# A change to a kernel

A Trainium2 kernel in Tile. Each change is traced through the code before it is run; then its result is given, and at the end why.

## The inputs

From the reference program:

~~~python
kernel_name = 'mk_adaln_d1_jaxref_r4_683526'
_drawn_inputs = setup_inputs
def setup_inputs(seed: int=0):
    np.random.seed(seed)
    _w = jnp.asarray
    def _L0_attn_setup():
        import jax, jax.numpy as jnp
        import numpy as np
        import math
        B, T, E = (1, 512, 256)
        H = 16
        D = E // H
        L = 64
        key = jax.random.key(seed)
        ks = jax.random.split(key, 7)
        s = lambda fan: 1.0 / math.sqrt(fan)
        return {'hidden_states': jax.random.normal(ks[0], (B, T, E), dtype=jnp.float32), 'Wq': jax.random.normal(ks[1], (E, E), dtype=jnp.float32) * s(E), 'Wk_down': jax.random.normal(ks[2], (L, E), dtype=jnp.float32) * s(E), 'Wv_down': jax.random.normal(ks[3], (L, E), dtype=jnp.float32) * s(E), 'q_to_latent': jax.random.normal(ks[4], (H, D, L), dtype=jnp.float32) * s(D), 'v_up': jax.random.normal(ks[5], (H, L, D), dtype=jnp.float32) * s(L), 'Wout': jax.random.normal(ks[6], (E, E), dtype=jnp.float32) * s(E)}
    _L0_attn_in = _L0_attn_setup()
    def _L0_ffn_setup():
        import jax, jax.numpy as jnp
        import numpy as np
        import math
        E = 16
        TOP_K = 2
        D = 256
        F = 1024
        SH = 512
        key = jax.random.key(seed)
        ks = jax.random.split(key, 10)
        s = lambda k, shape, fan: jax.random.normal(k, shape, jnp.float32) / np.sqrt(fan)
        return {'x': jax.random.normal(ks[0], (32, 64, D), jnp.float32), 'gate_w': s(ks[1], (E, D), D), 'up_w': s(ks[2], (E, F, D), D), 'up_b': s(ks[3], (E, F), D), 'gw': s(ks[4], (E, F, D), D), 'gb': s(ks[5], (E, F), D), 'down_w': s(ks[6], (E, D, F), F), 'down_b': s(ks[7], (E, D), F), 'sh_gate_w': s(ks[8], (SH, D), D), 'sh_up_w': s(ks[9], (SH, D), D), 'sh_down_w': s(jax.random.fold_in(key, 11), (D, SH), SH)}
    _L0_ffn_in = _L0_ffn_setup()
    _L0_c = _w((lambda *s: np.random.randn(*s).astype(np.float32) * 0.05)(8, 256))
    _L0_wmod = _w((lambda *s: np.random.randn(*s).astype(np.float32) * 0.05)(256, 6 * 256) * 256 ** (-0.5))
    _d = {'L0_attn_hidden_states': _L0_attn_in['hidden_states'], 'L0_attn_Wq': _L0_attn_in['Wq'], 'L0_attn_Wk_down': _L0_attn_in['Wk_down'], 'L0_attn_Wv_down': _L0_attn_in['Wv_down'], 'L0_attn_q_to_latent': _L0_attn_in['q_to_latent'], 'L0_attn_v_up': _L0_attn_in['v_up'], 'L0_attn_Wout': _L0_attn_in['Wout'], 'L0_ffn_gate_w': _L0_ffn_in['gate_w'], 'L0_ffn_up_w': _L0_ffn_in['up_w'], 'L0_ffn_up_b': _L0_ffn_in['up_b'], 'L0_ffn_gw': _L0_ffn_in['gw'], 'L0_ffn_gb': _L0_ffn_in['gb'], 'L0_ffn_down_w': _L0_ffn_in['down_w'], 'L0_ffn_down_b': _L0_ffn_in['down_b'], 'L0_ffn_sh_gate_w': _L0_ffn_in['sh_gate_w'], 'L0_ffn_sh_up_w': _L0_ffn_in['sh_up_w'], 'L0_ffn_sh_down_w': _L0_ffn_in['sh_down_w'], 'L0_c': _L0_c, 'L0_wmod': _L0_wmod}
    _x0 = _d['L0_attn_hidden_states']
    _d['L0_attn_hidden_states'] = jax.random.normal(jax.random.fold_in(jax.random.key(seed), 1), (8, 512, 256), dtype=_x0.dtype)
    del _x0
    return _d
def setup_inputs(seed=0):
    import zlib
    import numpy as np
    out = dict(_drawn_inputs(seed))
    spreads = {}
    factors = {'L0_ffn_up_b': 5.241, 'L0_ffn_gb': 5.091, 'L0_ffn_down_b': 6.25}
    for name, (base, spread) in spreads.items():
        noise = np.random.default_rng([zlib.crc32(name.encode()), seed]).standard_normal(out[name].shape)
        drawn = base * np.exp(spread * noise) if base else spread * noise
        out[name] = jnp.asarray(drawn.astype(out[name].dtype))
    for name, factor in factors.items():
        out[name] = (out[name] * factor).astype(out[name].dtype)
    return out
~~~

## The kernel

This version passes the check below. Parts that the changes do not touch are left out, as marked.

~~~python
from collections import deque
from contextlib import ExitStack
import numpy as np
import concourse.bass as bass
import concourse.tile as tile
from concourse import mybir
from concourse._compat import with_exitstack
from concourse.masks import make_identity
F32 = mybir.dt.float32
BF16 = mybir.dt.bfloat16
I32 = mybir.dt.int32
AF = mybir.ActivationFunctionType
ALU = mybir.AluOpType
AX = mybir.AxisListType
PSUM = bass.MemoryType.PSUM
DRAM = bass.MemoryType.DRAM
P = 128
B, T, D = 8, 512, 256
H, DH, L = 16, 16, 64
HS = 32
NG = 4
TT = T // P
NT = B * TT
KC = D // P
E, FF, CAP, SH = 16, 1024, 512, 512
NF = FF // P
NS = SH // P
NJ = CAP // P
HC, HF = CAP // 2, FF // 2
LAST = [0, 1, 2, 4, 5, 6, 3, 7]
ROW = D + E + D
PER_BIT = 1.0
EARLY = 2
SHARE = [(0, 0, 0, 0), *[(0, 1, 1, 1)] * 6, (2, 3, 3, 4)]
EPS = 1e-5
SCALE = 1.0 / 8.0
# ... lines 37 to 39 left out
EXP_C = [1.9875691500e-4, 1.3981999507e-3, 8.3334519073e-3, 4.1665795894e-2, 1.6666665459e-1, 5.0000001201e-1]
ROUND = 12582912.0
@with_exitstack
def block_kernel(ctx: ExitStack, tc: tile.TileContext, a: dict, out: bass.AP):
    nc = tc.nc
    const = ctx.enter_context(tc.tile_pool(name="const", bufs=1))
    dram = ctx.enter_context(tc.tile_pool(name="dram", bufs=1, space=DRAM))
    psum = ExitStack()
    ps = psum.enter_context(tc.tile_pool(name="ps", bufs=2, space=PSUM))
    ctx.enter_context(tc.manual_schedule())
    def bank(name):
        return ps.tile([P, T], F32, name=name, tag="m")
    def bank_s(name):
        return ps.tile([P, T], F32, name=name, tag="s", bufs=3)
    def bank_t(name):
        return ps.tile([P, T], F32, name=name, tag="t", bufs=3)
    rows_d = dram.tile([B * T, ROW], F32, name="rows_d")
    mod_d = dram.tile([B, 4 * D], F32, name="mod_d")
# ... lines 58 to 60 left out
    ident = const.tile([P, P], F32, name="ident")
    same = const.tile([P, P], F32, name="same")
    prior = const.tile([P, P], F32, name="prior")
    causal = const.tile([P, T], F32, name="causal")
    iota = const.tile([P, P], F32, name="iota")
    iota_j = const.tile([P, NJ], F32, name="iota_j")
    tok = const.tile([P, NT, 2], F32, name="tok")
    strip_one = const.tile([P, 1], F32, name="strip_one")
    strip_rest = const.tile([P, 1], F32, name="strip_rest")
    neg_half = const.tile([P, TT], F32, name="neg_half")
    saT = const.tile([P, KC, B], F32, name="saT")
    caT = const.tile([P, KC, B], F32, name="caT")
    mv = const.tile([P, NT, 2], F32, name="mv")
    rstd = const.tile([P, NT], F32, name="rstd")
    mv2 = const.tile([P, NT, 2], F32, name="mv2")
    rstd2 = const.tile([P, NT], F32, name="rstd2")
    sbT = const.tile([P, KC, B], F32, name="sbT")
    cbT = const.tile([P, KC, B], F32, name="cbT")
    scores = const.tile([P, TT, B, E], F32, name="scores")
    pos_lo = const.tile([P, E, NT], F32, name="pos_lo")
    pos_hi = const.tile([P, E, NT], F32, name="pos_hi")
    ffn = ExitStack()
    h2p = ffn.enter_context(tc.tile_pool(name="h2p", bufs=1, side="right"))
    fp = ffn.enter_context(tc.tile_pool(name="ffp", bufs=1, side="right"))
    x_all = h2p.tile([P, NT, D], F32, name="x_all")
    h2T = h2p.tile([P, KC, B * T], F32, name="h2T")
    wgate = h2p.tile([P, KC, E], F32, name="wgate")
    shg = h2p.tile([P, KC, SH], F32, name="shg")
    shu = h2p.tile([P, KC, SH], F32, name="shu")
    shd = h2p.tile([P, NS, D], F32, name="shd")
    att = ExitStack()
    wp = att.enter_context(tc.tile_pool(name="attw", bufs=1))
    ap = att.enter_context(tc.tile_pool(name="att", bufs=2))
    def load_x(b):
        nc.sync.dma_start(x_all[:, b * TT : (b + 1) * TT, :], x_v[:, b * TT : (b + 1) * TT, :])
    cT = wp.tile([P, KC, B], F32, name="cT")
# ... lines 97 to 100 left out
    wmod0 = wp.tile([P, KC, 512], F32, name="wmod0")
    nc.sync.dma_start(wmod0, wmod_v[:, :, 0:512])
    wkv = wp.tile([P, KC, 2 * L], F32, name="wkv")
    nc.sync.dma_start(wkv, a["wkv"].rearrange("(k p) n -> p k n", p=P))
    wq = wp.tile([P, KC, H * DH], F32, name="wq")
    nc.sync.dma_start(wq, a["wq"].rearrange("(k p) n -> p k n", p=P))
    wlat = wp.tile([P, H * DH], F32, name="wlat")
    nc.sync.dma_start(wlat, a["wlat"])
    wmod1 = fp.tile([P, 2, KC, 512], F32, name="wmod1", tag="mid")
# ... lines 110 to 112 left out
    wout = wp.tile([P, KC, D], F32, name="wout")
# ... lines 114 to 120 left out
    mx = [wp.tile([P, TT, P], F32, name=f"mx{i}", tag=f"mx{i}") for i in range(2)]
    for m in mx:
        nc.gpsimd.memset(m, 0.0)
    q_strips = [wp.tile([P, T], F32, name=f"q{k}", tag=f"q{k}") for k in range(4)]
    k_strips = [wp.tile([P, T], F32, name=f"k{k}", tag=f"k{k}") for k in range(4)]
    for t in q_strips:
        nc.gpsimd.memset(t, 0.0)
    v = wp.tile([P, TT, H, HS], F32, name="v")
# ... lines 129 to 140 left out
    def stats(n, dst):
        st = ap.tile([P, 6], F32, name="st", tag="st", bufs=2)
        nc.vector.bn_stats(st, x_all[:, n, :])
        nc.vector.bn_aggr(dst[:, n, :], st)
    def inv_std(b, dst, src):
        n = slice(b * TT, (b + 1) * TT)
        nc.vector.tensor_scalar_add(dst[:, n], src[:, n, 1], EPS)
        nc.gpsimd.tensor_tensor(dst[:, n], dst[:, n], neg_half, ALU.pow)
    warm = ap.tile([P, T], F32, name="oT", tag="oT")
    nc.vector.memset(warm, 0.0)
    for _ in range(5):
# ... lines 152 to 155 left out
    sc = wp.tile([P, KC, B], F32, name="sc")
# ... lines 157 to 175 left out
    mod_sb = wp.tile([B, 4 * D], F32, name="mod_sb")
    def modulate(n):
        pm = bank("pm")[0:B, :]
        for k in range(KC):
            nc.tensor.matmul(pm, lhsT=sc[:, k, :], rhs=wmod1[:, n, k, :], start=(k == 0), stop=(k == KC - 1))
        nc.vector.tensor_copy(mod_sb[:, n * 512 : (n + 1) * 512], pm)
    def modulate_t():
        pmT = bank("pmT2")[:, 0 : 2 * KC * B].rearrange("p (m b) -> p m b", b=B)
        for m in range(2 * KC):
            n, c = divmod(m, KC)
            o = (1 - n) * D + c * P
            for k in range(KC):
                nc.tensor.matmul(
                    pmT[:, m, :],
                    lhsT=wmod1[:, n, k, o : o + P],
# ... lines 191 to 196 left out
    def gate(o):
        g = mod_sb[:, o : o + D]
        sign = wp.tile([B, D], F32, name="sign")
        nc.gpsimd.tensor_scalar(sign, g, 0.0, 2.0, ALU.is_ge, ALU.mult)
        nc.gpsimd.tensor_scalar_add(sign, sign, -1.0)
        nc.gpsimd.tensor_tensor(g, g, sign, ALU.mult)
        nc.gpsimd.tensor_scalar_max(g, g, 0.25)
        nc.gpsimd.tensor_tensor(g, g, sign, ALU.mult)
    def put_gates():
        nc.gpsimd.tensor_scalar_add(mod_sb[:, 2 * D : 3 * D], mod_sb[:, 2 * D : 3 * D], 1.0)
        nc.sync.dma_start(mod_d[:, :], mod_sb)
    later = []
    def flush():
        while later:
            later.pop()()
    class Shared:
        def __init__(self, b, early):
            self.b, self.early = b, early
        def begin(self):
            self.mid = fp.tile([P, NS, T], F32, name="mid", tag="mid")
            self.gb = fp.tile([P, D], F32, name="gb", tag="gb")
            nc.sync.dma_start(self.gb, mod_d[self.b, 3 * D : 4 * D].partition_broadcast(P))
        def product(self, ps, w, f):
            for c in range(KC):
                nc.tensor.matmul(
                    ps,
                    lhsT=w[:, c, f * P : (f + 1) * P],
                    rhs=h2T[:, c, self.b * T : (self.b + 1) * T],
                    start=(c == 0),
                    stop=(c == KC - 1),
                )
        def gate(self, f):
            if f == 0:
                flush()
                self.begin()
            if self.early:
                pg = bank("pg2")
            else:
                pg = bank_s("pg2")
            self.product(pg, shg, f)
            self.sg = fp.tile([P, T], F32, name="sg2", tag="sg2", bufs=2)
            if self.early:
                nc.scalar.activation(self.sg, pg, AF.Tanh, scale=0.5)
                nc.vector.scalar_tensor_tensor(self.sg, self.sg, 1.0, pg, ALU.add, ALU.mult)
            else:
                nc.scalar.activation(self.sg, pg, AF.Silu)
        def up(self, f):
            mid, sg = self.mid[:, f, :], self.sg
            if self.early:
                pu = bank("pu2")
                self.product(pu, shu, f)
                nc.vector.scalar_tensor_tensor(mid, sg, 0.5, pu, ALU.mult, ALU.mult)
            else:
                pu = bank_t("pu2")
                self.product(pu, shu, f)
                flush()
                later.append(lambda: nc.vector.tensor_tensor(mid, pu, sg, ALU.mult))
        def down(self, i):
            flush()
            i2, ii = divmod(i, 2)
            if ii == 0:
                self.py = bank("py2").rearrange("p (i d) -> p i d", d=D)
            for f in range(NS):
                nc.tensor.matmul(
                    self.py[:, ii, :],
                    lhsT=self.mid[:, f, i * P : (i + 1) * P],
                    rhs=shd[:, f, :],
                    start=(f == 0),
                    stop=(f == NS - 1),
                )
            if ii == 1:
                if self.early:
                    self.put(self.py, i2)
                else:
                    later.append(lambda py=self.py: self.put(py, i2))
        def put(self, py, i2):
            ysb = fp.tile([P, 2, D], F32, name="ysb", tag="ysb", bufs=2)
            nc.vector.tensor_tensor(ysb, py, self.gb.unsqueeze(1).to_broadcast([P, 2, D]), ALU.mult)
            n = self.b * TT + 2 * i2
            nc.gpsimd.tensor_tensor(ysb, ysb, x_all[:, n : n + 2, :], ALU.add)
            nc.sync.dma_start(out_v[:, n : n + 2, :], ysb)
        def units(self):
            for f in range(NS):
                yield 1.75, lambda f=f: self.gate(f)
                yield 1.75, lambda f=f: self.up(f)
            for i in range(TT):
                yield 1.75, lambda i=i: self.down(i)
    class Second:
        def __init__(self, b):
            self.b = b
            self.n = slice(b * TT, (b + 1) * TT)
        def fetch(self):
            b = self.b
            self.mod = fp.tile([P, 2 * D], F32, name="mod2", tag="mod2")
            nc.sync.dma_start(self.mod, mod_d[b, D : 3 * D].partition_broadcast(P))
            nc.sync.dma_start(
                rows_v[:, self.n, D + E : ROW],
                mod_d[b, 3 * D : 4 * D].partition_broadcast(TT).partition_broadcast(P),
            )
        def norm(self, i):
            if i == 0:
                self.row = fp.tile([P, TT, D], F32, name="row", tag="row")
            n = self.b * TT + i
            nc.vector.tensor_scalar(
                self.row[:, i, :], x_all[:, n, :], mv2[:, n, 0:1], rstd2[:, n : n + 1], ALU.subtract, ALU.mult
            )
        def turn(self, c):
            b = self.b
            pt = bank("pt2")
            for i in range(TT):
                nc.tensor.transpose(pt[:, i * P : (i + 1) * P], self.row[:, i, c * P : (c + 1) * P], ident)
            nc.scalar.activation(
                h2T[:, c, b * T : (b + 1) * T], pt, AF.Identity, bias=sbT[:, c, b : b + 1], scale=cbT[:, c, b : b + 1]
            )
        def routed(self, i):
            row = self.row[:, i, :]
            nc.gpsimd.tensor_tensor(row, row, self.mod[:, D : 2 * D], ALU.mult)
            nc.gpsimd.tensor_tensor(row, row, self.mod[:, 0:D], ALU.add)
            if i == TT - 1:
                nc.sync.dma_start(rows_v[:, self.n, 0:D], self.row)
        def score(self):
            n0 = self.b * TT
            pz = bank("pz")[:, 0 : TT * E].rearrange("p (i e) -> p i e", e=E)
            for i in range(TT):
                for c in range(KC):
                    nc.tensor.matmul(
                        pz[:, i, :],
                        lhsT=h2T[:, c, (n0 + i) * P : (n0 + i + 1) * P],
                        rhs=wgate[:, c, :],
                        start=(c == 0),
                        stop=(c == KC - 1),
                    )
            nc.vector.tensor_scalar(scores[:, :, self.b, :], pz, 87.0, -87.0, ALU.min, ALU.max)
    def sigmoid(b0, nb):
        z = scores[:, :, b0 : b0 + nb, :].rearrange("p i b e -> p i (b e)")
        def t(name, dt=F32):
            return fp.tile([P, TT, 2 * E], dt, name=name, tag=name)[:, :, 0 : nb * E]
        k, two_k, r, p = t("sk"), t("s2k", I32), t("sr"), t("sp")
        nc.vector.tensor_scalar(k, z, -LOG2E, ROUND + 127.0, ALU.mult, ALU.add)
        nc.vector.tensor_single_scalar(two_k, k.bitcast(I32), 23, op=ALU.logical_shift_left)
        nc.vector.tensor_scalar_add(k, k, -(ROUND + 127.0))
        nc.vector.scalar_tensor_tensor(r, k, LN2_HI, z, ALU.mult, ALU.add)
        yield
        nc.vector.scalar_tensor_tensor(r, k, LN2_LO, r, ALU.mult, ALU.add)
        nc.vector.tensor_scalar_mul(p, r, -EXP_C[0])
        for i, c in enumerate([*EXP_C[1:], 1.0]):
            nc.vector.scalar_tensor_tensor(p, p, -c if i % 2 else c, r, ALU.add, ALU.mult)
            if i % 4 == 1:
                yield
        nc.vector.scalar_tensor_tensor(p, p, 1.0, two_k.bitcast(F32), ALU.add, ALU.mult)
        nc.vector.tensor_scalar_add(p, p, 1.0)
        nc.vector.reciprocal(z, p)
        for b in range(b0, b0 + nb):
            nc.sync.dma_start(rows_v[:, b * TT : (b + 1) * TT, D : D + E], scores[:, :, b, :])
        yield
    class Row:
        def __init__(self, b):
            self.b = b
        def xn(self, i):
            if i == 0:
                self.x = ap.tile([P, TT, D], F32, name="xn", bufs=1)
            n = self.b * TT + i
            eng = nc.vector if self.b == 0 else nc.gpsimd
            eng.tensor_scalar(
                self.x[:, i, :], x_all[:, n, :], mv[:, n, 0:1], rstd[:, n : n + 1], ALU.subtract, ALU.mult
            )
        def turn_h(self, c):
            if c == 0:
                self.hT = ap.tile([P, KC, T], F32, name="hT", bufs=1)
            pt = bank("pt")
            for i in range(TT):
                nc.tensor.transpose(pt[:, i * P : (i + 1) * P], self.x[:, i, c * P : (c + 1) * P], ident)
            nc.scalar.activation(
                self.hT[:, c, :], pt, AF.Identity, bias=saT[:, c, self.b : self.b + 1], scale=caT[:, c, self.b : self.b + 1]
            )
        def latents(self):
            self.lat = ap.tile([P, T], F32, name="lat", bufs=1)
            pl = bank("pl")
            for c in range(KC):
                nc.tensor.matmul(pl, lhsT=wkv[:, c, :], rhs=self.hT[:, c, :], start=(c == 0), stop=(c == KC - 1))
            nc.scalar.copy(self.lat, pl)
        def value(self, i2):
            pv = bank("pv").rearrange("p (i h w) -> p i h w", h=H, w=DH)
            for ii in range(2):
                i = 2 * i2 + ii
                nc.tensor.matmul(
                    pv[:, ii, :, :].rearrange("p h w -> p (h w)"),
                    lhsT=self.lat[L : 2 * L, i * P : (i + 1) * P],
                    rhs=wlat[L : 2 * L, :],
                    start=True,
                    stop=True,
                )
            for ii in range(2):
                nc.scalar.copy(v[:, 2 * i2 + ii, :, 0:DH], pv[:, ii, :, :])
        def load_ga(self):
            self.ga = ap.tile([P, D], F32, name="ga", bufs=1)
            nc.sync.dma_start(self.ga, mod_d[self.b, 0:D].partition_broadcast(P))
            self.wo = ap.tile([P, KC, D], F32, name="wo", bufs=1)
        def gated(self, c):
            nc.gpsimd.tensor_tensor(self.wo[:, c, :], wout[:, c, :], self.ga, ALU.mult)
        def turn_heads(self, c):
            if c == 0:
                self.hdT = ap.tile([P, KC, T], F32, name="hdT", bufs=1)
            pt = bank("pht")
            for i in range(TT):
                nc.tensor.transpose(pt[:, i * P : (i + 1) * P], self.heads[:, i, c * P : (c + 1) * P], ident)
            nc.scalar.copy(self.hdT[:, c, :], pt)
        def residual(self, i2):
            py = bank("py").rearrange("p (i d) -> p i d", d=D)
            for ii in range(2):
                i = 2 * i2 + ii
                for c in range(KC):
                    nc.tensor.matmul(
                        py[:, ii, :],
                        lhsT=self.hdT[:, c, i * P : (i + 1) * P],
                        rhs=self.wo[:, c, :],
                        start=(c == 0),
                        stop=(c == KC - 1),
                    )
            n = self.b * TT + 2 * i2
            nc.vector.tensor_tensor(x_all[:, n : n + 2, :], py, x_all[:, n : n + 2, :], ALU.add)
    rows = [Row(b) for b in range(B)]
    class Step:
        def __init__(self, n):
            self.n = n
            self.b, self.g = divmod(n, NG)
            self.r = rows[self.b]
            self.m = mx[n % len(mx)]
            self.q, self.k = q_strips[n % 4], k_strips[n % 4]
        def strip(self, j):
            return slice(j * HS, (j + 1) * HS)
        def spread(self, rows, name, strips):
            t = ap.tile([P, T], F32, name=name, tag="heads8", bufs=2)
            nc.scalar.copy(t, rows)
            for g in range(2):
                eng = nc.scalar if self.n == 0 and name == "k8" else nc.sync
                eng.dma_start(strips[(self.n + g) % 4][0:P:2, :], t[g * P // 2 : (g + 1) * P // 2, :])
        def query(self):
            pq = bank("pq")
            for c in range(KC):
                nc.tensor.matmul(
                    pq,
                    lhsT=wq[:, c, self.g * P // 2 : (self.g + 2) * P // 2],
                    rhs=self.r.hT[:, c, :],
                    start=(c == 0),
                    stop=(c == KC - 1),
                )
            self.spread(pq, "q8", q_strips)
        def key(self):
            pk = bank("pk")
            nc.tensor.matmul(
                pk, lhsT=wlat[0:L, self.g * P // 2 : (self.g + 2) * P // 2], rhs=self.r.lat[0:L, :], start=True, stop=True
            )
            self.spread(pk, "k8", k_strips)
        def scores(self, j, i):
            n = (i + 1) * P
            sc_ps = bank_t("sc_ps") if self.n == 0 and j % 2 else bank_s("sc_ps")
            k = self.strip(j)
            nc.tensor.matmul(sc_ps[:, 0:n], lhsT=self.q[k, i * P : (i + 1) * P], rhs=self.k[k, 0:n], start=True, stop=True)
            return sc_ps
        def maxima(self, sc_ps, j, i):
            n = (i + 1) * P
            o = j * HS + 1
            nc.vector.tensor_tensor_reduce(
# ... lines 461 to 465 left out
                ALU.add,
                ALU.max,
                self.m[:, i, o : o + 1],
            )
        def fold(self):
            pt = bank_s("pmx")
            for i in range(TT):
                nc.tensor.transpose(pt[:, i * P : (i + 1) * P], self.m[:, i, :], ident)
            nc.vector.scalar_tensor_tensor(self.q, self.q, strip_rest[:, 0:1], pt, ALU.mult, ALU.subtract)
        def scores_t(self, j, c):
            n = T - c * P
            st_ps = bank_t("st_ps")
            k = self.strip(j)
            nc.tensor.matmul(
                st_ps[:, 0:n], lhsT=self.k[k, c * P : (c + 1) * P], rhs=self.q[k, c * P : T], start=True, stop=True
            )
            return st_ps
        def exps(self, st_ps, j, c):
# ... lines 484 to 486 left out
            if j == 0:
                self.p[c] = ap.tile([P, NG, n], F32, name=f"p{c}", tag=f"p{c}", bufs=1)
# ... lines 489 to 500 left out
        def context(self, cs):
# ... lines 502 to 512 left out
            if cs[-1] == TT - 1:
                self.oT = ap.tile([P, T], F32, name="oT")
                nc.scalar.copy(self.oT, self.po)
        def divide(self):
            if self.g == 0:
                self.r.heads = ap.tile([P, TT, D], F32, name="heads", bufs=1)
# ... lines 519 to 524 left out
            rec = ap.tile([P, TT, NG, 1], F32, name="rec")
# ... lines 526 to 531 left out
            )
    steps = [Step(n) for n in range(B * NG)]
    seconds = [Second(b) for b in range(B)]
    shared = deque()
    SLOTS = 2 * TT + 1
    def plan(n):
        b, g = divmod(n, NG)
        todo = []
        def add(slot, us, fn):
            todo.append((slot, us, fn))
        if n < 0:
            for k in range(2):
                add(6 + k, 1.7, lambda k=k: modulate(k))
            return todo
        if n == 0:
            add(1, 1.8, modulate_t)
# ... lines 548 to 550 left out
        if n == 2:
            add(0, 0.0, lambda: gate(0))
            add(4, 0.0, lambda: gate(3 * D))
            add(8, 0.0, put_gates)
        if g == (1 if b > 0 else 2) and b + 1 < B:
            for c in range(KC):
                add(0, 0.5, lambda c=c: rows[b + 1].turn_h(c))
            add(0, 1.7, rows[b + 1].latents)
        if n + 2 < len(steps) and n % 2 == 0:
            add(0, 1.7, steps[n + 2].query)
            if g > 0:
                add(0, 0.9, steps[n + 2].key)
            else:
                add(1, 1.8, lambda: (steps[n + 2].key(), rows[b].value(0)))
                add(1, 0.9, lambda: rows[b].value(1))
        if g == 0 and b > 0:
            for c in range(KC):
                add(4, 0.5, lambda c=c: rows[b - 1].turn_heads(c))
            add(5, 0.0, seconds[b - 1].fetch)
        if g == 1 and b > 0:
            for i2 in range(TT // 2):
                add(0, 1.7, lambda i2=i2: rows[b - 1].residual(i2))
        if g == (0 if b > 0 else 1) and b + 1 < B:
            for i in range(TT):
                add(1 + i if b > 0 else 2 * i, 0.0, lambda i=i: rows[b + 1].xn(i))
        if g == 2 and b > 0:
            for i in range(TT):
                add(i, 0.0, lambda i=i: stats((b - 1) * TT + i, mv2))
                add(i + 4, 0.0, lambda i=i: seconds[b - 1].norm(i))
            add(3, 0.0, lambda: inv_std(b - 1, rstd2, mv2))
        if g == 3 and b > 0:
            for c in range(KC):
                add(0, 0.5, lambda c=c: seconds[b - 1].turn(c))
            add(2, 1.8, seconds[b - 1].score)
            for i in range(TT):
                add(2 + 2 * i, 0.0, lambda i=i: seconds[b - 1].routed(i))
        if g == 3:
            add(4, 0.0, rows[b].load_ga)
        if g == 3 and b + 2 < B:
            for i in range(TT):
                add(2 * i + 1, 0.0, lambda i=i: stats((b + 2) * TT + i, mv))
        if g == 0 and b > 0:
            for c in range(KC):
                add(5 + 2 * c, 0.0, lambda c=c: rows[b - 1].gated(c))
        if g == 3 and b + 2 < B:
            add(8, 0.0, lambda: inv_std(b + 2, rstd, mv))
        if g == 0 and b % 2 == 1 and b > 1:
            s = sigmoid(b - 3, 2)
            for i in range(4):
                add(2 * i + 1, 0.0, lambda: next(s))
        if g == 3 and 0 < b <= EARLY:
            shared.extend(Shared(b - 1, True).units())
        for _ in range(SHARE[b][g]):
            if shared:
                add(2, *shared.popleft())
        return todo
    DVE_US = (1.65, 1.65, 1.39, 1.39, 1.12, 1.12, 0.85, 0.85)
    OWN_US = (0.5, 3.0, 1.1, 1.5, 0.9, 0.7, 0.7, 0.5, 0.5)
    def laid_out(todo):
        slots = [[] for _ in range(SLOTS)]
# ... lines 611 to 613 left out
        for k in range(SLOTS):
            room.append(total * sum(due[: k + 1]) / sum(due) - sum(OWN_US[: k + 1]))
        for s, us, fn in todo:
            if us == 0.0:
                slots[s].append(fn)
        for s, us, fn in todo:
            if us > 0.0:
                floor = max(floor, s)
                while floor < SLOTS - 1 and done + us / 2 > room[floor]:
                    floor += 1
                slots[floor].append(fn)
                done += us
        return slots
    for i in range(TT):
        rows[0].xn(i)
    for c in range(KC):
        rows[0].turn_h(c)
    rows[0].latents()
    steps[0].query()
    steps[0].key()
    for b in range(2, B):
        load_x(b)
    nc.sync.dma_start(wgate, a["wgate"].rearrange("(k p) n -> p k n", p=P))
    nc.sync.dma_start(shg, a["shg"].rearrange("(k p) n -> p k n", p=P))
    nc.sync.dma_start(shu, a["shu"].rearrange("(k p) n -> p k n", p=P))
    nc.sync.dma_start(shd, a["shd"].rearrange("(k p) n -> p k n", p=P))
    late = deque()
    for n in range(-1, len(steps)):
        last = steps[n - 1] if n > 0 else None
        now = steps[n] if n >= 0 else None
        nxt = steps[n + 1] if n + 1 < len(steps) else None
        slots = laid_out(plan(n))
        def fill(k):
            for fn in slots[k]:
                fn()
        fill(0)
        if now is not None:
# ... lines 651 to 653 left out
        for k in range(2 * TT):
            c, half = divmod(k, 2)
            for jj in range(2):
                if nxt is not None:
                    j = 2 * (1 - half) + jj
                    nxt.maxima(nxt.scores(j, TT - 1 - c), j, TT - 1 - c)
                if now is not None:
                    j = 2 * half + jj
                    now.exps(now.scores_t(j, c), j, c)
            if last is not None and k == 0:
                last.context([2, 3])
            if last is not None and k == 2:
                last.divide()
            fill(k + 1)
    for b in range(EARLY, B):
        late.extend(fn for _, fn in Shared(b, False).units())
    def work(k=1):
        for _ in range(k):
            if late:
                late.popleft()()
    z = seconds[B - 1]
    z.fetch()
    tail = [
        lambda: steps[-1].context(list(range(TT))),
        steps[-1].divide,
        *[lambda c=c: rows[B - 1].gated(c) for c in range(KC)],
        *[lambda c=c: rows[B - 1].turn_heads(c) for c in range(KC)],
        *[lambda i2=i2: rows[B - 1].residual(i2) for i2 in range(TT // 2)],
        *[lambda i=i: stats((B - 1) * TT + i, mv2) for i in range(TT)],
        lambda: inv_std(B - 1, rstd2, mv2),
        *[lambda i=i: z.norm(i) for i in range(TT)],
        *[lambda c=c: z.turn(c) for c in range(KC)],
        z.score,
    ]
    for fn in tail:
        fn()
        work()
    for i in range(TT):
        z.routed(i)
    for _ in sigmoid(B - 2, 2):
        pass
    flush()
    att.close()
    ew = ctx.enter_context(tc.tile_pool(name="ew", bufs=2))
    ub = const.tile([P, E, NF], F32, name="ub")
    nc.sync.dma_start(ub, a["ub"])
    gbias = const.tile([P, E, NF], F32, name="gbias")
    nc.sync.dma_start(gbias, a["gb"])
    def load(e):
        gu = ew.tile([P, 2, KC, FF], F32, name="gu")
        nc.sync.dma_start(gu[:, 0], a["gw"][e].rearrange("(k p) f -> p k f", p=P))
        nc.sync.dma_start(gu[:, 1], a["up"][e].rearrange("(k p) f -> p k f", p=P))
        dw = ew.tile([P, NF, D], F32, name="dw")
        nc.sync.dma_start(dw, a["dw"][e].rearrange("(k p) n -> p k n", p=P))
        db = ew.tile([P, D], F32, name="db")
        nc.sync.dma_start(db, a["db"][e].partition_broadcast(P))
        return gu, dw, db
    weights = {e: load(e) for e in range(2)}
    with tc.tile_pool(name="srch", bufs=2) as sp, tc.tile_pool(name="srch1", bufs=1) as s1:
        def rowwise(t):
            return t.rearrange("p i b e -> p i (b e)")
        s2 = s1.tile([P, T], F32, name="s2")
# ... lines 716 to 719 left out
        cand = s1.tile([P, 1], I32, name="cand")
        nc.vector.memset(cand, 1 << 29)
        th = cand.bitcast(F32)
        mask = s1.tile([P, T], F32, name="mask")
        def count(op, out, dst):
            nc.vector.tensor_scalar(dst, s2, th[:, 0:1], None, op, ALU.add, accum_out=out)
        owed = 0.0
        for bit in range(29, -1, -1):
            part = sp.tile([P, 1], F32, name="part")
# ... lines 729 to 732 left out
            drop = sp.tile([P, 1], I32, name="drop")
# ... lines 734 to 741 left out
        gt = s1.tile([P, T], F32, name="gt")
        eq = s1.tile([P, T], F32, name="eq")
        parts = s1.tile([P, 2], F32, name="parts")
# ... lines 745 to 750 left out
        at = s1.tile([P, 3], F32, name="at")
# ... lines 752 to 754 left out
        one = s1.tile([P, 1], F32, name="one")
        nc.vector.memset(one, 1.0)
        for k, m in enumerate((gt, eq)):
            run = s1.tile([P, T], F32, name="run")
# ... lines 759 to 767 left out
        def placed(t):
            return t.rearrange("p e (b i) -> p i b e", i=TT)
        less = s1.tile([P, TT, B, E], I32, name="less")
# ... lines 771 to 777 left out
    with ExitStack() as s:
        fx = s.enter_context(tc.tile_pool(name="fx", bufs=2))
        QT = NT // 4
        class Fetch:
            def __init__(self, e):
                self.e = e
                self.at_q = fx.tile([P, NT, P], BF16, name="at_q")
                self.at_j = fx.tile([P, NT, NJ], F32, name="at_j")
                self.num = fx.tile([P, NT, 2, NJ], BF16, name="num")
            def hot(self, k):
                e = self.e
                n = slice(k * QT, (k + 1) * QT)
                nc.vector.tensor_tensor(
                    self.at_q[:, n, :],
                    pos_lo[:, e, n].unsqueeze(2).to_broadcast([P, QT, P]),
                    iota.unsqueeze(1).to_broadcast([P, QT, P]),
                    ALU.is_equal,
                )
            def numbers(self):
                nc.vector.tensor_tensor(
                    self.at_j,
                    pos_hi[:, self.e, :].unsqueeze(2).to_broadcast([P, NT, NJ]),
                    iota_j.unsqueeze(1).to_broadcast([P, NT, NJ]),
                    ALU.is_equal,
                )
                for k in range(2):
                    nc.vector.tensor_tensor(
                        self.num[:, :, k, :], self.at_j, tok[:, :, k : k + 1].to_broadcast([P, NT, NJ]), ALU.mult
                    )
            def index(self):
# ... lines 808 to 816 left out
                part = fx.tile([P, 2, NJ], F32, name="part2")
                nc.vector.tensor_copy(part, pi)
                self.idx = fx.tile([P, NJ], I32, name="idx", bufs=4)
# ... lines 820 to 822 left out
            def gather(self):
                self.rows = fx.tile([P, NJ, ROW], F32, name="rows", bufs=3)
                for j in range(NJ):
                    nc.gpsimd.indirect_dma_start(
                        out=self.rows[:, j, :],
                        out_offset=None,
                        in_=rows_d[:, :],
                        in_offset=bass.IndirectOffsetOnAxis(ap=self.idx[:, j : j + 1], axis=0),
                    )
            def turn(self):
                self.xT = ep.tile([P, KC, CAP], F32, name="xT")
                for c in range(KC):
                    pt = bank("pxt")
                    for j in range(NJ):
                        nc.tensor.transpose(pt[:, j * P : (j + 1) * P], self.rows[:, j, c * P : (c + 1) * P], ident)
                    nc.scalar.copy(self.xT[:, c, :], pt)
            def sums(self):
                b11, b12 = (self.xT[:, 0, j * HC : (j + 1) * HC] for j in range(2))
                b21, b22 = (self.xT[:, 1, j * HC : (j + 1) * HC] for j in range(2))
                self.t = ep.tile([P, 4, HC], F32, name="xsum")
                t1, t2, t3, t4 = (self.t[:, k, :] for k in range(4))
                nc.vector.tensor_tensor(t1, b12, b11, ALU.subtract)
                nc.vector.tensor_tensor(t3, b22, b12, ALU.subtract)
                nc.vector.tensor_tensor(t2, b22, t1, ALU.subtract)
                nc.vector.tensor_tensor(t4, b21, t2, ALU.subtract)
        def weight_sums(gu):
            t = wx.tile([P, 4, 2, HF], F32, name="wsum")
            s1, s2, s3, s4 = (t[:, k] for k in range(4))
            a11, a21 = (gu[:, :, 0, i * HF : (i + 1) * HF] for i in range(2))
            a12, a22 = (gu[:, :, 1, i * HF : (i + 1) * HF] for i in range(2))
            todo = [(s1, a21, a22, ALU.add), (s3, a11, a21, ALU.subtract), (s2, s1, a11, ALU.subtract), (s4, a12, s2, ALU.subtract)]
            return t, [lambda o=o, x=x, y=y, op=op: nc.gpsimd.tensor_tensor(o, x, y, op) for o, x, y, op in todo]
        class Unit:
            def __init__(self, e, k, f):
                self.e, self.k, self.f = e, k, f
            def product(self, q, w, x, start=False):
                nc.tensor.matmul(self.u[:, q, :], lhsT=w, rhs=x, start=start, stop=True, skip_group_check=not start)
            def first(self, gu, ws, t):
                k, f = self.k, self.f
                lo, hi = slice(f * P, (f + 1) * P), slice(HF + f * P, HF + (f + 1) * P)
                self.a11, self.a12, self.a22 = gu[:, k, 0, lo], gu[:, k, 1, lo], gu[:, k, 1, hi]
                self.s = [ws[:, n, k, lo] for n in range(4)]
                self.x, self.t = t.xT, t.t
                self.u = ps.tile([P, 4, HC], F32, name="eu", tag="u", bufs=3)
                self.product(3, self.s[1], self.t[:, 1, :], start=True)
                self.product(2, self.s[2], self.t[:, 2, :])
                self.product(1, self.s[0], self.t[:, 0, :], start=True)
                self.product(0, self.a11, self.x[:, 0, 0:HC])
            def sums(self):
                u = self.u
                c2, c0, c3 = (ep.tile([P, HC], F32, name=f"c{n}") for n in (2, 0, 3))
                nc.scalar.copy(c2, u[:, 2, :])
                nc.scalar.copy(c0, u[:, 0, :])
                nc.vector.tensor_tensor(c3, u[:, 3, :], c0, ALU.add)
                nc.vector.tensor_tensor(
                    u[:, 1:3, :], u[:, 1:3, :], c3.unsqueeze(1).to_broadcast([P, 2, HC]), ALU.add
                )
                nc.vector.tensor_tensor(u[:, 3, :], u[:, 1, :], c2, ALU.add)
            def second(self):
                self.product(1, self.s[3], self.x[:, 1, HC:CAP])
                self.product(0, self.a12, self.x[:, 1, 0:HC])
                self.product(2, self.a22, self.t[:, 3, :])
            def blocks(self):
                for i in range(2):
                    yield self.f + i * NF // 2, self.u[:, 2 * i : 2 * i + 2, :].rearrange("p j n -> p (j n)")
        def gated(e, f, pg):
            sg = ep.tile([P, CAP], F32, name="esg", bufs=4)
            nc.scalar.activation(sg, pg, AF.Silu, bias=gbias[:, e, f : f + 1])
            return sg
        def scaled(e, f, pu, sg, mid):
            nc.vector.scalar_tensor_tensor(mid[:, f, :], pu, ub[:, e, f : f + 1], sg, ALU.add, ALU.mult)
        def up_gate(e, gu, f, xT, mid):
            u = ps.tile([P, 4, HC], F32, name="eu", tag="u", bufs=3)
# ... lines 896 to 906 left out
        class Down:
            def __init__(self, e, w, j2, t, mid):
                self.e, self.dw, self.db, self.j2, self.t, self.mid = e, w[1], w[2], j2, t, mid
                self.todo = deque((jj, n) for jj in range(2) for n in range(NF))
# ... lines 911 to 923 left out
            def rows(self):
                e, j2, t, py = self.e, self.j2, self.t, self.py
                eo = ep.tile([P, 2, D], F32, name="eo", bufs=4)
# ... lines 927 to 957 left out
        ps = s.enter_context(tc.tile_pool(name="pse", bufs=2, space=PSUM))
        wx = s.enter_context(tc.tile_pool(name="wx", bufs=2))
        ep = s.enter_context(tc.tile_pool(name="ex", bufs=2))
        fetches[0].turn()
        ws = None
        for e in range(E):
# ... lines 964 to 985 left out
            mid = ep.tile([P, NF, CAP], F32, name="emid", bufs=1)
            def after(k):
                for fn in parts[k]:
                    fn()
            def turn():
                if e + 1 < E:
                    fetches[e + 1].turn()
                    fetches[e + 1].sums()
            def unit(e, n):
                f, k = divmod(n, 2)
                return Unit(e, k, f)
# ... lines 997 to 1033 left out
def kernel(**inputs):
# ... lines 1035 to 1062 left out
    for name, v in laid.items():
        v = np.ascontiguousarray(v)
        arrays[f"in_{name}"] = v
        args[name] = nc.dram_tensor(f"in_{name}", v.shape, mybir.dt.from_np(v.dtype), kind="ExternalInput").ap()
    out = nc.dram_tensor("out_0", (B * T, D), F32, kind="ExternalOutput").ap()
# ... lines 1068 to 1072 left out
~~~

## The check

Each version is built for the chip and then run in the instruction-level simulator with its race detector on. The run must end, and the outputs must be finite and agree with the reference within bounds. A version can fail by a data race, a semaphore race, a deadlock, NaN or inf, wrong values, a read of memory that it has not written, or a refusal by the build. The simulator fills memory that was never written with NaN and refuses most reads of bytes that still belong to an earlier tile. Tile gives a tile its slot at its first write; tiles of one tag take their slots in the order in which the code first writes them, while other ready work may be reordered; a deadlock over slots is found when the kernel is built.

## Change 1, to the kernel above

~~~diff
--- before.py
+++ after.py
@@ -216,47 +216,49 @@
             self.mid = fp.tile([P, NS, T], F32, name="mid", tag="mid")
             self.gb = fp.tile([P, D], F32, name="gb", tag="gb")
             nc.sync.dma_start(self.gb, mod_d[self.b, 3 * D : 4 * D].partition_broadcast(P))
-        def product(self, ps, w, f):
-            for c in range(KC):
-                nc.tensor.matmul(
-                    ps,
-                    lhsT=w[:, c, f * P : (f + 1) * P],
-                    rhs=h2T[:, c, self.b * T : (self.b + 1) * T],
-                    start=(c == 0),
-                    stop=(c == KC - 1),
-                )
-        def gate(self, f):
-            if f == 0:
-                flush()
-                self.begin()
-            if self.early:
-                pg = bank("pg2")
-            else:
-                pg = bank_s("pg2")
-            self.product(pg, shg, f)
+        def product(self, ps, w, f, c):
+            nc.tensor.matmul(
+                ps,
+                lhsT=w[:, c, f * P : (f + 1) * P],
+                rhs=h2T[:, c, self.b * T : (self.b + 1) * T],
+                start=(c == 0),
+                stop=(c == KC - 1),
+            )
+        def gate(self, f, c):
+            if c == 0:
+                if f == 0:
+                    flush()
+                    self.begin()
+                self.pg = bank("pg2") if self.early else bank_s("pg2")
+            self.product(self.pg, shg, f, c)
+            if c < KC - 1:
+                return
+            pg = self.pg
             self.sg = fp.tile([P, T], F32, name="sg2", tag="sg2", bufs=2)
             if self.early:
                 nc.scalar.activation(self.sg, pg, AF.Tanh, scale=0.5)
                 nc.vector.scalar_tensor_tensor(self.sg, self.sg, 1.0, pg, ALU.add, ALU.mult)
             else:
                 nc.scalar.activation(self.sg, pg, AF.Silu)
-        def up(self, f):
-            mid, sg = self.mid[:, f, :], self.sg
+        def up(self, f, c):
+            if c == 0:
+                self.pu = bank("pu2") if self.early else bank_t("pu2")
+            self.product(self.pu, shu, f, c)
+            if c < KC - 1:
+                return
+            mid, sg, pu = self.mid[:, f, :], self.sg, self.pu
             if self.early:
-                pu = bank("pu2")
-                self.product(pu, shu, f)
                 nc.vector.scalar_tensor_tensor(mid, sg, 0.5, pu, ALU.mult, ALU.mult)
             else:
-                pu = bank_t("pu2")
-                self.product(pu, shu, f)
                 flush()
                 later.append(lambda: nc.vector.tensor_tensor(mid, pu, sg, ALU.mult))
-        def down(self, i):
-            flush()
+        def down(self, i, h):
             i2, ii = divmod(i, 2)
-            if ii == 0:
-                self.py = bank("py2").rearrange("p (i d) -> p i d", d=D)
-            for f in range(NS):
+            if h == 0:
+                flush()
+                if ii == 0:
+                    self.py = bank("py2").rearrange("p (i d) -> p i d", d=D)
+            for f in range(h * NS // 2, (h + 1) * NS // 2):
                 nc.tensor.matmul(
                     self.py[:, ii, :],
                     lhsT=self.mid[:, f, i * P : (i + 1) * P],
@@ -264,7 +266,7 @@
                     start=(f == 0),
                     stop=(f == NS - 1),
                 )
-            if ii == 1:
+            if ii == 1 and h == 1:
                 if self.early:
                     self.put(self.py, i2)
                 else:
@@ -277,10 +279,13 @@
             nc.sync.dma_start(out_v[:, n : n + 2, :], ysb)
         def units(self):
             for f in range(NS):
-                yield 1.75, lambda f=f: self.gate(f)
-                yield 1.75, lambda f=f: self.up(f)
-            for i in range(TT):
-                yield 1.75, lambda i=i: self.down(i)
+                for c in range(KC):
+                    yield c == 0, lambda f=f, c=c: self.gate(f, c)
+                for c in range(KC):
+                    yield c == 0, lambda f=f, c=c: self.up(f, c)
+            for i in range(TT):
+                for h in range(2):
+                    yield i % 2 == 0 or h == 0, lambda i=i, h=h: self.down(i, h)
     class Second:
         def __init__(self, b):
             self.b = b
@@ -314,19 +319,21 @@
             nc.gpsimd.tensor_tensor(row, row, self.mod[:, 0:D], ALU.add)
             if i == TT - 1:
                 nc.sync.dma_start(rows_v[:, self.n, 0:D], self.row)
-        def score(self):
+        def score(self, tiles=range(TT)):
             n0 = self.b * TT
-            pz = bank("pz")[:, 0 : TT * E].rearrange("p (i e) -> p i e", e=E)
-            for i in range(TT):
+            for i in tiles:
+                if i == 0:
+                    self.pz = bank("pz")[:, 0 : TT * E].rearrange("p (i e) -> p i e", e=E)
                 for c in range(KC):
                     nc.tensor.matmul(
-                        pz[:, i, :],
+                        self.pz[:, i, :],
                         lhsT=h2T[:, c, (n0 + i) * P : (n0 + i + 1) * P],
                         rhs=wgate[:, c, :],
                         start=(c == 0),
                         stop=(c == KC - 1),
                     )
-            nc.vector.tensor_scalar(scores[:, :, self.b, :], pz, 87.0, -87.0, ALU.min, ALU.max)
+                if i == TT - 1:
+                    nc.vector.tensor_scalar(scores[:, :, self.b, :], self.pz, 87.0, -87.0, ALU.min, ALU.max)
     def sigmoid(b0, nb):
         z = scores[:, :, b0 : b0 + nb, :].rearrange("p i b e -> p i (b e)")
         def t(name, dt=F32):
@@ -369,12 +376,14 @@
             nc.scalar.activation(
                 self.hT[:, c, :], pt, AF.Identity, bias=saT[:, c, self.b : self.b + 1], scale=caT[:, c, self.b : self.b + 1]
             )
-        def latents(self):
-            self.lat = ap.tile([P, T], F32, name="lat", bufs=1)
-            pl = bank("pl")
-            for c in range(KC):
-                nc.tensor.matmul(pl, lhsT=wkv[:, c, :], rhs=self.hT[:, c, :], start=(c == 0), stop=(c == KC - 1))
-            nc.scalar.copy(self.lat, pl)
+        def latents(self, cs=range(KC)):
+            for c in cs:
+                if c == 0:
+                    self.lat = ap.tile([P, T], F32, name="lat", bufs=1)
+                    self.pl = bank("pl")
+                nc.tensor.matmul(self.pl, lhsT=wkv[:, c, :], rhs=self.hT[:, c, :], start=(c == 0), stop=(c == KC - 1))
+                if c == KC - 1:
+                    nc.scalar.copy(self.lat, self.pl)
         def value(self, i2):
             pv = bank("pv").rearrange("p (i h w) -> p i h w", h=H, w=DH)
             for ii in range(2):
@@ -401,20 +410,21 @@
             for i in range(TT):
                 nc.tensor.transpose(pt[:, i * P : (i + 1) * P], self.heads[:, i, c * P : (c + 1) * P], ident)
             nc.scalar.copy(self.hdT[:, c, :], pt)
-        def residual(self, i2):
-            py = bank("py").rearrange("p (i d) -> p i d", d=D)
-            for ii in range(2):
-                i = 2 * i2 + ii
-                for c in range(KC):
-                    nc.tensor.matmul(
-                        py[:, ii, :],
-                        lhsT=self.hdT[:, c, i * P : (i + 1) * P],
-                        rhs=self.wo[:, c, :],
-                        start=(c == 0),
-                        stop=(c == KC - 1),
-                    )
-            n = self.b * TT + 2 * i2
-            nc.vector.tensor_tensor(x_all[:, n : n + 2, :], py, x_all[:, n : n + 2, :], ALU.add)
+        def residual(self, i):
+            i2, ii = divmod(i, 2)
+            if ii == 0:
+                self.py = bank("py").rearrange("p (i d) -> p i d", d=D)
+            for c in range(KC):
+                nc.tensor.matmul(
+                    self.py[:, ii, :],
+                    lhsT=self.hdT[:, c, i * P : (i + 1) * P],
+                    rhs=self.wo[:, c, :],
+                    start=(c == 0),
+                    stop=(c == KC - 1),
+                )
+            if ii == 1:
+                n = self.b * TT + 2 * i2
+                nc.vector.tensor_tensor(x_all[:, n : n + 2, :], self.py, x_all[:, n : n + 2, :], ALU.add)
     rows = [Row(b) for b in range(B)]
     class Step:
         def __init__(self, n):
@@ -431,17 +441,19 @@
             for g in range(2):
                 eng = nc.scalar if self.n == 0 and name == "k8" else nc.sync
                 eng.dma_start(strips[(self.n + g) % 4][0:P:2, :], t[g * P // 2 : (g + 1) * P // 2, :])
-        def query(self):
-            pq = bank("pq")
-            for c in range(KC):
+        def query(self, cs=range(KC)):
+            for c in cs:
+                if c == 0:
+                    self.pq = bank("pq")
                 nc.tensor.matmul(
-                    pq,
+                    self.pq,
                     lhsT=wq[:, c, self.g * P // 2 : (self.g + 2) * P // 2],
                     rhs=self.r.hT[:, c, :],
                     start=(c == 0),
                     stop=(c == KC - 1),
                 )
-            self.spread(pq, "q8", q_strips)
+                if c == KC - 1:
+                    self.spread(self.pq, "q8", q_strips)
         def key(self):
             pk = bank("pk")
             nc.tensor.matmul(
@@ -555,9 +567,11 @@
         if g == (1 if b > 0 else 2) and b + 1 < B:
             for c in range(KC):
                 add(0, 0.5, lambda c=c: rows[b + 1].turn_h(c))
-            add(0, 1.7, rows[b + 1].latents)
+            for c in range(KC):
+                add(0, 0.86, lambda c=c: rows[b + 1].latents([c]))
         if n + 2 < len(steps) and n % 2 == 0:
-            add(0, 1.7, steps[n + 2].query)
+            for c in range(KC):
+                add(0, 0.86, lambda c=c: steps[n + 2].query([c]))
             if g > 0:
                 add(0, 0.9, steps[n + 2].key)
             else:
@@ -568,8 +582,8 @@
                 add(4, 0.5, lambda c=c: rows[b - 1].turn_heads(c))
             add(5, 0.0, seconds[b - 1].fetch)
         if g == 1 and b > 0:
-            for i2 in range(TT // 2):
-                add(0, 1.7, lambda i2=i2: rows[b - 1].residual(i2))
+            for i in range(TT):
+                add(0, 0.86, lambda i=i: rows[b - 1].residual(i))
         if g == (0 if b > 0 else 1) and b + 1 < B:
             for i in range(TT):
                 add(1 + i if b > 0 else 2 * i, 0.0, lambda i=i: rows[b + 1].xn(i))
@@ -581,7 +595,8 @@
         if g == 3 and b > 0:
             for c in range(KC):
                 add(0, 0.5, lambda c=c: seconds[b - 1].turn(c))
-            add(2, 1.8, seconds[b - 1].score)
+            for i in range(0, TT, 2):
+                add(2, 0.9, lambda i=i: seconds[b - 1].score([i, i + 1]))
             for i in range(TT):
                 add(2 + 2 * i, 0.0, lambda i=i: seconds[b - 1].routed(i))
         if g == 3:
@@ -600,9 +615,12 @@
                 add(2 * i + 1, 0.0, lambda: next(s))
         if g == 3 and 0 < b <= EARLY:
             shared.extend(Shared(b - 1, True).units())
-        for _ in range(SHARE[b][g]):
-            if shared:
-                add(2, *shared.popleft())
+        k = 2 * SHARE[b][g]
+        left = False
+        while shared and (k > 0 or left):
+            left, fn = shared.popleft()
+            add(2, 0.88, fn)
+            k -= 1
         return todo
     DVE_US = (1.65, 1.65, 1.39, 1.39, 1.12, 1.12, 0.85, 0.85)
     OWN_US = (0.5, 3.0, 1.1, 1.5, 0.9, 0.7, 0.7, 0.5, 0.5)
@@ -668,7 +686,7 @@
     for b in range(EARLY, B):
         late.extend(fn for _, fn in Shared(b, False).units())
     def work(k=1):
-        for _ in range(k):
+        for _ in range(2 * k):
             if late:
                 late.popleft()()
     z = seconds[B - 1]
@@ -678,7 +696,7 @@
         steps[-1].divide,
         *[lambda c=c: rows[B - 1].gated(c) for c in range(KC)],
         *[lambda c=c: rows[B - 1].turn_heads(c) for c in range(KC)],
-        *[lambda i2=i2: rows[B - 1].residual(i2) for i2 in range(TT // 2)],
+        *[lambda i=i: rows[B - 1].residual(i) for i in range(TT)],
         *[lambda i=i: stats((B - 1) * TT + i, mv2) for i in range(TT)],
         lambda: inv_std(B - 1, rstd2, mv2),
         *[lambda i=i: z.norm(i) for i in range(TT)],
~~~

### Trace

1. The diff, hunk by hunk.
- `Shared.product/gate/up/down`: each unit becomes two halves. `self.pg`, `self.pu` and `self.py` stay live between halves (tags m, s, t).
- `units`: yields a flag and a half-unit, 24 halves per batch in place of 12 units.
- `Second.score`, `Row.latents`, `Row.residual`, `Step.query`: split, holding `self.pz`, `self.pl`, `self.py`, `self.pq` (tag m, 2 banks).
- `plan`: costs 0.86, 0.9 and 0.88, with a `left` loop over `shared`.
- `work`: pops `2 * k`.
- `tail`: four residual entries replace two.

2. `Shared.gate`. At c=0 `self.pg` is allocated and `product(..., 0)` issues with `start=(c == 0)`. At c=1, `stop=(c == KC - 1)` with KC=2, then the activation. The function returns early only when `c < KC - 1`, so at c=0 nothing reads the half sum. `self.sg` is made at c=1 of gate f and read at c=1 of up f. Gate f+1 comes after that in the deque, so `self.sg` is the right one. The `mid, sg, pu` captured by the late lambda are locals of one call, so no later attribute write reaches them.

3. `down`. For h=0, f runs 0,1; for h=1, f runs 2,3. `start` is true only at f=0 and `stop` only at f=3. Region `[:, 0, :]` is complete before `[:, 1, :]` starts. The Trainium skill says a first matmul clears the written bits of its bank in the quadrants it writes, not data, so clearing after region 0 is finished loses nothing. `put` runs once, at i odd and h=1. The same argument holds for `residual` (ii=0 closes over c=0,1 before ii=1) and for `score` (each i closes over c, and the clamp runs at i=3). Matmuls that fall between two halves go to other banks, whose bits are separate.

4. Can a plan end with a group open? Flags: gate c=0 is True, c=1 is False; up likewise. For down, (0,0), (0,1) and (1,0) are True and (1,1) is False. The loop runs while `k > 0 or left`, so it stops only after a False. With k=2 a gate pulls 2 halves; at a down pair it pulls 4 and k reaches -2. No shared bank crosses a plan.

5. Do all early halves get issued? Groups per batch: 8 of two and 2 of four. Share-1 plans: b1g3, b2g1 to g3, b3g1 to g3, b4g1 to g3 make ten groups, so Shared(0) ends at b4g3. b5 and b6 take six groups of Shared(1). At b7g0 k=4 takes gate 3 and up 3; at b7g1 k=6 takes both down groups. The deque is empty by b7g1. Shared(1) is added at b2g3, after Shared(0) in the deque, so the single `mid` and `gb` slots are taken in order.

6. Can tag m, with 2 banks, run out in the main loop? `laid_out` walks the us>0 entries in list order with `floor` never falling, so halves of one group are adjacent among bank users. The printed us=0 entries (stats, inv_std, xn, norm, routed, gates, load_ga, gated, fetch, sigmoid) allocate no PSUM. At most one split tile is open. Between slots `context` and `divide` may take an m bank; their bodies are partly left out. A comparison settles the capacity: before the change, down(0) of Shared(0) was unit 8, in b4g2, and down(1) was unit 9, in b4g3, so `py2` stayed open over a whole context, a divide, two `turn` tiles and `pz`. One held m bank therefore leaves enough for them, and slots come from whichever is free, not strict rotation. The new code holds one at most there as well. After `fill(0)` the next fill comes only after `last.context([2, 3])`, which copies `po` out, so `po` does not span a fill in the printed loop.

7. Do fixed-slot entries overtake split ones? `routed(i)` overwrites `self.row` from slot 2, while `turn` must transpose first. In g=3, `turn(0)` and `turn(1)` are the first two costed entries, unchanged at 0.5. Part of `laid_out` is left out; if `total` follows the sum of costs, g=3 totals are 0.01 higher or more (b4g3 has four halves), which enlarges `room` and cannot push turns later. At b7g3 the deque was empty before and is empty now. b7g2 now has no costed entry, as n=3 already has none in the printed lines, so no new kind of input arises.

8. Buffers with one slot. `lat` is re-made by latents(b+1) in g=1, while key and value of row b for it are in g=0. For b=0, latents(1) is in n=2 and precedes steps[4].query and key in list order. `hT` of b+1 is made in g=1, and the last query of row b is in g=0. `stats` of mv2 is in g=2, after all four residual calls of g=1. `turn_heads` has floor 4, after divide at k=2. `scores` for batch 1 is clamped in b2g3, before `sigmoid(0, 2)` in b3g0. The strips written by `spread` for n+2 and n+3 are those of n-2 and n-1, whose reads are earlier in order. Each closes.

9. Late phase. `work()` pops two halves, exactly one old unit, since each old unit is two halves. Tail length is 1+1+2+2+4+4+1+4+2+1 = 22, so units w0 to w21 are issued: Shared(2) w0..w11, Shared(3) w12..w21.
 - Tail 6 opens residual bank A; w6 is gate(3) in tag s. Tail 7 closes A by its vector add; w7 is up(3) in tag t.
 - Tail 8 opens B; w8 is down(0), which flushes and opens C. A is already closed, so B and C fill the two banks.
 - Tail 9 closes B with no new m tile. w9 finishes C and queues `put`. w10 flushes that put, then opens D; B is free in any case.
 - Does any third m tile appear while B and C are open? Tail 9 only reuses `self.py` of the row; nothing else is issued. No cycle.
 - Tail 19 and 20 are turns, each closed at once. w20 opens E; tail 21 takes `pz` beside E and closes it; w21 finishes E.

10. After the tail, `later` holds the put of E, where before it held a `mid` product. The printed `flush()` before `att.close()` issues it; it reads `self.gb` and `x_all`, both in right-side pools. Units left are 50 rather than 52. The consumers in the search are left out; with `work` they see whole units, and its `if late` guards an empty deque.

11. Names. `late.extend(fn for _, fn in ...)` still matches the pair yielded. `add(2, 0.88, fn)` no longer uses the flag as a cost, so no half is taken for us=0. All calls of `residual`, `latents`, `query` and `score` match: the default ranges serve `rows[0].latents()`, `steps[0].query()` and `z.score`. Operands and engines are the old ones.

12. Weighing. No fault was found. The riskiest new access is w8's `py2` beside an open residual bank in the tail, closed by `if ii == 1:` with the vector add of A in tail 7 and by tail 9 allocating nothing. What remains is the left-out consumers of `late` and `laid_out`. The forecast is a pass.

Verdict before the run: it passes the check (chance of passing: 90 in 100).

### Result

The version passed the check.

## Why change 1 passed

A near version deadlocked:

~~~text
DeadlockException: Deadlock detected!
Tile po_4386 (needed by I-4387, InstMatmult from kernel.py::518) is waiting for a slot of tag 'm' of pool 'ps' (bufs=2); all of that tag's slots are held by pq_4378, py2_4357.
If the tiles on a line above must be live at the same time, raise bufs= for their tag or give some of them another tag.
  line 1083, in kernel: with tile.TileContext(nc) as tc:
~~~

From that version to this one:

~~~diff
--- before.py
+++ after.py
@@ -281,10 +281,10 @@
             for f in range(NS):
                 for c in range(KC):
-                    yield 0.88, lambda f=f, c=c: self.gate(f, c)
+                    yield c == 0, lambda f=f, c=c: self.gate(f, c)
                 for c in range(KC):
-                    yield 0.88, lambda f=f, c=c: self.up(f, c)
+                    yield c == 0, lambda f=f, c=c: self.up(f, c)
             for i in range(TT):
                 for h in range(2):
-                    yield 0.88, lambda i=i, h=h: self.down(i, h)
+                    yield i % 2 == 0 or h == 0, lambda i=i, h=h: self.down(i, h)
     class Second:
         def __init__(self, b):
@@ -616,7 +616,10 @@
         if g == 3 and 0 < b <= EARLY:
             shared.extend(Shared(b - 1, True).units())
-        for _ in range(2 * SHARE[b][g]):
-            if shared:
-                add(2, *shared.popleft())
+        k = 2 * SHARE[b][g]
+        left = False
+        while shared and (k > 0 or left):
+            left, fn = shared.popleft()
+            add(2, 0.88, fn)
+            k -= 1
         return todo
     DVE_US = (1.65, 1.65, 1.39, 1.39, 1.12, 1.12, 0.85, 0.85)
~~~

The easiest place to break is tag `m`, which has `bufs=2`, when `last.context([0, 1])` runs after `fill(0)`. The split `query` can leave `pq` open there, with c=1 in a later slot. The message shows that `po` also needs an `m` slot, so no other `m` tile may be open.

The passing code ensures this with `while shared and (k > 0 or left)` and `yield i % 2 == 0 or h == 0`. After down(0,0), down(0,1) and down(1,0), `left` is true. The plan therefore continues to down(1,1), whose `put` reads `py2`. Within a plan, halves of one group are adjacent among the costed entries, so at most one split tile is open.

The near version took exactly `2 * SHARE[b][g]` halves. Where SHARE is 1, down(0) and down(1) fell in different plans, and `py2` crossed between them. By count, down(2) of Shared(0) falls in b5g1 and down(3) in b5g2. That last plan, n=22, is even and puts its `query` halves before `shared`. `pq` and `py2` then hold both slots while `po` waits, as the message says. That it was this plan is likely; the message names no step.

The kernel before the change also carried `py2` across plans. Its unsplit `query` protected it, since it issued the read of `pq` in the same call.

The slot rule comes from the message and the code.

On a chip. No chip run of this version is shown, and a pass in the simulator leaves that open.

The trace in hindsight. The forecast was right. Step 4 decided it: it worked out the flags and concluded "No shared bank crosses a plan." Step 6 added that costed halves stay adjacent, so at most one split tile is open. Recounted: 24 halves per batch, ten share plans for Shared(0), 22 tail entries, and 50 units left where there were 52.

Step 6 rested partly on left-out `context` and `divide` bodies, and steps 7 and 10 on left-out lines of `laid_out` and the consumers of `late`. The pass settles that these give no slot cycle, since a deadlock over slots is found when the kernel is built. Step 12 named the tail's `py2` as the riskiest access; the near run points to `py2` with a half-done `pq` around `po`.

To carry over. When work that fills a PSUM tile is split into separately scheduled halves, list every tile of that tag that can be open at each point where another tile of the tag is first written, including those carried over from the previous plan, and compare with `bufs`.
